# A change to a kernel

A Trainium2 kernel in raw Bass. Each change is traced through the code before it is run; then its result is given, and at the end why.

## The inputs

From the reference program:

~~~python
kernel_name = 'mk_perceiver_d2_seqx_r8_8c9abf'
~~~

The reference program's inputs, by name, type and shape:

~~~text
x: float32 [8, 32, 512]
ctx_4096: float32 [8, 512, 512]
L0_xattn_W_lin1: float32 [64, 256]
L0_xattn_b_lin1: float32 [64]
L0_xattn_W_lin2: float32 [64, 256]
L0_xattn_b_lin2: float32 [64]
L0_xattn_W_conv1: float32 [32, 64]
L0_xattn_W_conv2: float32 [64, 64]
L0_xattn_W_conv3: float32 [32, 128]
L0_attn_Wq: float32 [512, 4096]
L0_attn_bq: float32 [4096]
L0_attn_Wk: float32 [512, 4096]
L0_attn_bk: float32 [4096]
L0_attn_Wv: float32 [512, 4096]
L0_attn_bv: float32 [4096]
L0_attn_Wo: float32 [4096, 512]
L0_attn_bo: float32 [512]
L0_attn_gq: float32 [4096]
L0_attn_gk: float32 [4096]
L0_ffn_U1: float32 [512, 128]
L0_ffn_V1: float32 [128, 2752]
L0_ffn_U2: float32 [1376, 128]
L0_ffn_V2: float32 [128, 512]
L0_ffn_b1: float32 [2752]
L0_ffn_b2: float32 [512]
L1_xattn_Wq: float32 [512, 512]
L1_xattn_Wk: float32 [512, 128]
L1_xattn_Wv: float32 [512, 128]
L1_xattn_Wo: float32 [512, 512]
L1_attn_Lambda_ri: float32 [64, 2]
L1_attn_p_ri: float32 [64, 2]
L1_attn_q_ri: float32 [64, 2]
L1_attn_Vc_ri: float32 [64, 64, 2]
L1_attn_Ct_ri: float32 [1, 64, 2]
L1_attn_Bp: float32 [64, 1]
L1_attn_D: float32 [1]
L1_attn_log_step: float32 [1]
L1_ffn_w1: float32 [1792, 512]
L1_ffn_mean_w1: float32 [1792, 512]
L1_ffn_w2: float32 [512, 1792]
L1_ffn_mean_w2: float32 [512, 1792]
L1_ffn_w3: float32 [1792, 512]
L1_ffn_mean_w3: float32 [1792, 512]
~~~

## The kernel

This version passes the check below. Parts that the changes do not touch are left out, as marked.

~~~python
from contextlib import ExitStack
import numpy as np
import concourse.bass as bass
from concourse import mybir
F32 = mybir.dt.float32
F16 = mybir.dt.float16
BF16 = mybir.dt.bfloat16
I32 = mybir.dt.int32
ALU = mybir.AluOpType
ACT = mybir.ActivationFunctionType
AX = mybir.AxisListType
P = 128
B, C, N = 8, 32, 512
ROWS = B * C
RT = ROWS // P
KC = N // P
QB = P // C
METHODS = 4
WIN = 10
NUM_BITS = 10
CONSTANTS = ("ident", "identb", "iota", "headmask", "mask", "mask0", "times", "kvmask")
class Steps:
    def __init__(self, eng, sem, base=0):
        self.eng, self.sem, self.base, self.n = eng, sem, base, 0
    def __call__(self, ins):
        self.n += 1
        ins.then_inc(self.sem, 1)
        self.eng.wait_ge(self.sem, self.base + self.n)
# ... lines 29 to 38 left out
class Scope:
    def __init__(self, nc, name):
        self.nc, self.name, self.stack = nc, name, ExitStack()
# ... lines 42 to 48 left out
    def sb(self, name, shape, dt=F32):
        return self.stack.enter_context(self.nc.sbuf_tensor(f"{self.name}_{name}", shape, dt))
# ... lines 51 to 58 left out
    def sem(self, name):
        handle = self.nc.alloc_semaphore(f"{self.name}_{name}")
        USED.append(handle)
        return handle
def phase_setup(nc, T, D):
    with Scope(nc, "setup") as s:
        loaded = s.sem("loaded")
        with nc.Block() as block:
            @block.sync
            def _(sp):
                sp.dma_start(T["x"][:], D["x"].rearrange("b c n -> (b c) n").rearrange("(t p) n -> p t n", p=P)).then_inc(loaded, 16)
                for name in CONSTANTS:
                    sp.dma_start(T[name][:], D[name]).then_inc(loaded, 16)
                sp.wait_ge(loaded, 16 * (1 + len(CONSTANTS)))
            @block.vector
            def _(dve):
                nc.vector.memset(T["ones"][:], 1.0)
def phase_layernorm(nc, T, name, early=None):
    with Scope(nc, name) as s:
# ... lines 78 to 84 left out
        step, var_ready, std_ready, xn_ready, turn_ready = (s.sem(n) for n in ("step", "var", "std", "xn", "turn"))
        with nc.Block() as block:
            @block.sync
            def _(sp):
                if early:
                    early(sp)
            @block.vector
            def _(dve):
# ... lines 93 to 100 left out
                for t in range(RT):
                    nc.vector.tensor_scalar(T["xn"][:, t, :], T["x"][:, t, :], mv[:, t, 0:1], rstd[:, t:t + 1],
                                            ALU.subtract, ALU.mult).then_inc(xn_ready, 1)
# ... lines 104 to 106 left out
            def _(act):
                act.wait_ge(var_ready, 1)
                nc.scalar.activation(std[:], var[:], ACT.Sqrt).then_inc(std_ready, 1)
                act.wait_ge(turn_ready, 2)
                nc.scalar.copy(T["xnT"][:, :, P:2 * P], turned[1][:].rearrange("p (c r) -> p c r", c=KC))
            @block.tensor
            def _(pe):
                for t in range(RT):
                    pe.wait_ge(xn_ready, t + 1)
                    for c in range(KC):
                        last = nc.tensor.transpose(turned[t][:, c * P:(c + 1) * P], T["xn"][:, t, c * P:(c + 1) * P], T["ident"][:])
                    last.then_inc(turn_ready, 1)
class ContextKV:
    def __init__(self, nc, s, D):
        self.nc, self.D = nc, D
        self.wk, self.wv = s.sb("wk", [P, KC, P]), s.sb("wv", [P, KC, P])
        self.ctxT = [s.sb(f"ctxT{u}", [P, KC, N]) for u in range(2)]
        self.kT = [s.sb(f"kT{u}", [P, N]) for u in range(2)]
        self.val = [s.sb(f"val{u}", [P, N]) for u in range(2)]
        self.kP = [s.ps(f"kp{u}", [P, N]) for u in range(2)]
        self.vP = [s.ps(f"vp{u}", [P, N]) for u in range(2)]
        self.weights_in, self.made, self.copied = s.sem("kvw"), s.sem("kvmade"), s.sem("kvcopied")
        self.ctx_in = [s.sem(f"ctxin{u}") for u in range(2)]
        self.stored = [s.sem(f"kvstored{u}") for u in range(2)]
    def move(self, sp):
        D = self.D
        for w, name in ((self.wk, "xWk"), (self.wv, "xWv")):
            sp.dma_start(w[:], D[name].rearrange("(c p) n -> p c n", p=P)).then_inc(self.weights_in, 16)
        def load(b, u):
            sp.dma_start(self.ctxT[u][:], D["ctxT"][:, bass.ds(b * N, N)].rearrange("(c p) n -> p c n", p=P)
                         ).then_inc(self.ctx_in[u], 16)
# ... lines 138 to 143 left out
        with sp.Fori(0, B // 2 - 1) as j:
            for u in range(2):
                sp.wait_ge(self.made, j * 2 + (u + 1))
                load(j * 2 + (u + 2), u)
                sp.wait_ge(self.copied, j * 2 + (u + 1))
                store(j * 2 + u, u)
        for b in range(B - 2, B):
            sp.wait_ge(self.copied, b + 1)
# ... lines 152 to 154 left out
    def multiply(self, pe, b, u, nth, first=False):
        nc = self.nc
        pe.wait_ge(self.ctx_in[u], nth * 16 + 16)
        if not first:
            pe.wait_ge(self.copied, b - 1)
# ... lines 160 to 165 left out
        mm.then_inc(self.made, 1)
# ... lines 167 to 176 left out
    def evacuate(self, act, b, u, nth, first=False):
        act.wait_ge(self.made, b + 1)
# ... lines 179 to 181 left out
        self.nc.scalar.copy(self.val[u][:], self.vP[u][:]).then_inc(self.copied, 1)
# ... lines 183 to 191 left out
def phase_sort(nc, T, D):
    with Scope(nc, "sort") as s:
# ... lines 194 to 215 left out
        order = s.sb("order", [P, METHODS * B, KC])
# ... lines 217 to 220 left out
        (step, loaded, low_ready, low_out, low_in, key_ready, keyT_ready, turned, keys_out, lstep, earlier_ready) = (
            s.sem(n) for n in ("step", "loaded", "low", "lowout", "lowin", "key", "keyT", "turned", "keysout", "lstep", "earlier"))
        keys_in = [s.sem(f"keysin{m}") for m in range(METHODS)]
        signed, tied = s.sem("signed"), s.sem("tied")
# ... lines 225 to 227 left out
        with nc.Block() as block:
            @block.sync
            def _(sp):
                for c in range(3):
                    sp.dma_start(rows[c * B:(c + 1) * B, :], D["ctx_4096"][:, c, :]).then_inc(loaded, 16)
                sp.dma_start(pts[:], D["pts"].rearrange("p (c t) -> p c t", t=KC)).then_inc(loaded, 16)
                context.move(sp)
            @block.gpsimd
            def _(pool):
                go = Steps(pool, lstep)
                go(nc.gpsimd.memset(earlier[:], 1.0))
                go(nc.gpsimd.memset(later[:], 1.0))
                go(nc.gpsimd.affine_select(out=earlier[:], in_=earlier[:], compare_op=ALU.is_gt, fill=0.0, base=0,
                                           pattern=[[P, KC], [-1, N]], channel_multiplier=1))
                go(nc.gpsimd.affine_select(out=later[:], in_=later[:], compare_op=ALU.is_gt, fill=0.0, base=0,
                                           pattern=[[-P, KC], [1, N]], channel_multiplier=-1))
                nc.gpsimd.tensor_tensor(earlier[:], earlier[:], later[:], ALU.subtract).then_inc(earlier_ready, 1)
            @block.tensor
            def _(pe):
                context.multiply_most(pe)
                pe.wait_ge(key_ready, 1)
                nc.tensor.transpose(keyP[:], key[:].bitcast(F32), T["ident"][:]).then_inc(turned, 1)
                context.multiply_rest(pe)
            @block.scalar
            def _(act):
# ... lines 253 to 255 left out
                act.dma_start(lowB[:], bass.AP(low_d.tensor, 0, [[0, P], [2, 3 * B], [1, 2]])).then_inc(low_in, 16)
# ... lines 257 to 261 left out
                for m in range(METHODS):
                    act.dma_start(keysB[:, m * w:(m + 1) * w],
                                  bass.AP(keys_d.tensor, m * w, [[0, P], [1, w]])).then_inc(keys_in[m], 16)
                act.sem_inc(signed, KC)
                for m in range(METHODS):
                    act.wait_ge(keys_in[m], 16)
                    with act.Fori(0, B) as b:
                        for t in range(KC):
                            act.wait_ge(signed, b * KC + (m * B * KC + t + 1))
                            nc.scalar.activation(signs[t][:], keysB[:, bass.ds(b * N + m * w, N)], ACT.Sign, scale=-1.0,
                                                 bias=key[:].bitcast(F32)[:, bass.ds(b * KC + (m * B * KC + t), 1)],
                                                 accum_out=order[:, bass.ds(b + m * B, 1), t]).then_inc(signed, 1)
# ... lines 274 to 276 left out
            def _(dve):
                go = Steps(dve, step)
# ... lines 279 to 283 left out
                go(vec.tensor_tensor(high[R, 0:1], high[R, 0:1], low[R, 0:1], ALU.subtract))
# ... lines 285 to 289 left out
                go(vec.tensor_tensor(v[:], pts[:], lowB[:, :, 0:1].to_broadcast(shape), ALU.subtract))
# ... lines 291 to 294 left out
                go(vec.tensor_tensor(vf[:], vf[:], over[:], ALU.subtract))
# ... lines 296 to 343 left out
                for m in range(METHODS):
                    dve.wait_ge(keys_in[m], 16)
                    with dve.Fori(0, B) as b:
                        for t in range(KC):
                            dve.wait_ge(tied, b * KC + (m * B * KC + t + 1))
                            vec.scalar_tensor_tensor(out=equals[t][:], in0=keysB[:, bass.ds(b * N + m * B * N, N)],
                                                     scalar=keyF[:, bass.ds(b * KC + (m * B * KC + t), 1)],
                                                     in1=earlier[:, t, :], op0=ALU.is_equal, op1=ALU.mult,
                                                     accum_out=ties[:, bass.ds(b + m * B, 1), t]).then_inc(tied, 1)
                dve.wait_ge(tied, (METHODS * B + 1) * KC)
                dve.wait_ge(signed, (METHODS * B + 1) * KC)
                go(vec.tensor_tensor(order[:], order[:], ties[:], ALU.add))
                go(vec.tensor_scalar(T["rank"][:].rearrange("p (a t) -> p a t", t=KC), order[:], float(N - 1), 0.5,
                                     ALU.add, ALU.mult))
BLK = 12
SPAN = BLK + WIN - 1
PAD = WIN // 2
BLOCKS = -(-N // BLK)
NP = BLOCKS * BLK
EXT = 528
HEADS = 4
PERM = ((2, 0, 3, 1), (1, 3, 0, 2))
SCORE_LAG, EXP_LAG, SUM_LAG, TURN_LAG, OUT_LAG, ADD_LAG = 1, 2, 3, 4, 5, 6
UNROLL = 4
def phase_turn(nc, T, src, dst, name):
    with Scope(nc, name) as s:
        turned = [s.ps(f"turned{t}", [P, KC * P]) for t in range(RT)]
        turn_ready = s.sem("turn")
        with nc.Block() as block:
            @block.tensor
            def _(pe):
                for t in range(RT):
                    for c in range(KC):
                        last = nc.tensor.transpose(turned[t][:, c * P:(c + 1) * P], T[src][:, t, c * P:(c + 1) * P], T["ident"][:])
                    last.then_inc(turn_ready, 1)
            @block.vector
            def _(dve):
                dve.wait_ge(turn_ready, 1)
                nc.vector.tensor_copy(T[dst][:, :, 0:P], turned[0][:].rearrange("p (c r) -> p c r", c=KC))
            @block.scalar
# ... lines 384 to 399 stand in the diff
        with nc.Block() as block:
            @block.sync
            def _(sp):
                sp.dma_start(feat_d.rearrange("(t p n) -> p t n", p=P, n=N), T[src][:]).then_inc(feat_out, 16)
# ... lines 404 to 412 stand in the diff
                nc.gpsimd.tensor_copy(ext[:, :, PAD + N:EXT], ext[:, :, PAD + N - 1:PAD + N].to_broadcast([P, B, EXT - PAD - N]))
            @block.vector
# ... lines 415 to 429 stand in the diff
                                dve.wait_ge(place_used, pair * (2 * MT) + (u * MT + i + 1))
                                vec.tensor_scalar(place[i % RING][:], W["iota"][:],
                                                  T["rank"][:, bass.ds((b * KC) + (m * B * KC + t), 1)], None,
                                                  ALU.is_equal).then_inc(place_ready, 1)
            @block.tensor
            def _(pe):
# ... lines 436 to 470 stand in the diff
        wd = s.sb("wd", [P, HEADS, O])
        F16c = s.sb("F16c", [P, B, N], F16)
        FR = s.sb("FR", [P, B, N])
        high = s.sb("high", [P, B, EXT], F16)
        wp = s.ps("wp", [P, 2 * O + 1])
# ... lines 476 to 494 stand in the diff
                        nc.tensor.matmul(wp[m * C:(m + 1) * C, half * O:(half + 1) * O],
                                         lin[:, at:at + METHODS * (C - 1) + 1:METHODS], convT[:, 0:O], start=True, stop=True)
                nc.tensor.matmul(wp[:, 2 * O:2 * O + 1], convT[:], bl[:], start=True, stop=True).then_inc(made, 1)
                pe.wait_ge(split, 1)
                i = 0
                for g in range(NG):
                    for h in range(HEADS):
                        if i >= 2:
                            pe.wait_ge(copied, i - 1)
                        for r in range(PER):
                            rows = slice(r * O, (r + 1) * O)
                            b = g * PER + r
                            nc.tensor.matmul(vp[i % 2][rows, :], wd[:, h, :], ext[:, b, 0:N], start=True, stop=True)
                            mm = nc.tensor.matmul(vq[i % 2][rows, :], wd[:, h, :], ext[:, b, N:EXT], start=True, stop=True)
                        mm.then_inc(done, 1)
                        i += 1
                pe.wait_ge(rounded, 1)
                for g in range(NG):
                    if g >= 2:
                        pe.wait_ge(own_copied, g - 1)
                    for r in range(PER):
                        rows = slice(r * O, (r + 1) * O)
                        b = g * PER + r
                        nc.tensor.matmul(cp[g % 2][rows, :], wc[:], FR[:, b, :], start=True, stop=False)
                        mm = nc.tensor.matmul(cp[g % 2][rows, :], wdn[:], F4[:, b, 0:N], start=False, stop=True)
                    mm.then_inc(own_made, 1)
            @block.vector
            def _(dve):
                vec = nc.vector
                go = Steps(dve, step)
                dve.wait_ge(made, 1)
                go(vec.tensor_copy(bias[:], wp[:, 2 * O:2 * O + 1]))
                go(vec.tensor_copy(wc[:], wp[:, 0:O]))
                go(vec.tensor_scalar(wdn[:], wp[:, O:2 * O], -1.0, None, ALU.mult))
                for h in range(HEADS):
                    go(vec.tensor_scalar(wd[:, h, :], wp[:, O:2 * O], T["headmask"][:, h:h + 1], None, ALU.mult))
                vec.memset(W["own"][:, :, N:NP], 0.0).then_inc(split, 1)
# ... lines 532 to 534 left out
                vec.tensor_tensor(W["lo"][:], ext[:], high[:], ALU.subtract)
                for g in range(NG):
                    dve.wait_ge(own_made, g + 1)
                    vec.tensor_scalar(W["own"][:, g, 0:N], cp[g % 2][:], bias[:], None, ALU.add).then_inc(own_copied, 1)
            @block.scalar
            def _(act):
                i = 0
                for g in range(NG):
                    for h in range(HEADS):
                        act.wait_ge(done, i + 1)
                        nc.scalar.copy(W["VT"][:, g, h, 0:N], vp[i % 2][:])
                        nc.scalar.copy(W["VT"][:, g, h, N:EXT], vq[i % 2][:]).then_inc(copied, 1)
                        i += 1
def phase_window_attention(nc, T, D, W, O, name):
    G = O // C
    PER = P // O
    NG = B // PER
    M = BLK * WIN
    K = HEADS * SPAN
    S = QB * K
    HC = QB * HEADS
    ext, F4 = W["ext"], W["F4"]
# ... lines 557 to 560 left out
    with Scope(nc, name) as s:
        diff = [s.sb(f"diff{u}", [P, QB, BLK, WIN], F16) for u in range(2)]
        centred = [s.sb(f"centred{u}", [M, QB, HEADS, SPAN]) for u in range(UNROLL)]
        prob = [s.sb(f"prob{u}", [M, QB, HEADS, SPAN]) for u in range(UNROLL)]
        pnorm = [s.sb(f"pnorm{u}", [M, QB, HEADS, SPAN]) for u in range(2)]
# ... lines 566 to 568 left out
        probT = [s.sb(f"probT{u}", [K, QB * M]) for u in range(2)]
# ... lines 570 to 572 left out
        halves = {part: s.sb(part, [P, QB, HEADS, EXT], F16) for part in ("hi", "lo")}
# ... lines 574 to 579 left out
        best = W["new"]
        scoreP = [s.ps(f"score{u}", [M, QB, HEADS, SPAN]) for u in range(2)]
        probP = [s.ps(f"prob_t{u}", [K, QB * M]) for u in range(2)]
        vP = [s.ps(f"v_t{u}", [K, G * P]) for u in range(2)]
        outP = [s.ps(f"outp{u}", [P, G, M]) for u in range(2)]
        (diff_ready, score_ready, sub_done, exp_done, inv_done, norm_done, win_ready, turned, copied, out_ready, added,
         top_done, sum_done, pstep, var_ready, std_ready, mult_done) = (
            s.sem(n) for n in ("diff", "score", "sub", "exp", "inv", "norm", "win", "turned", "copied", "outr", "added",
                               "top", "sum", "pstep", "var", "std", "mult"))
        def ticks(eng, body, before=None, after=None):
            for q in range(B // QB):
                if before:
                    before(q)
# ... lines 593 to 595 left out
                with eng.Fori(0, rounds) as j:
# ... lines 597 to 608 left out
        high_ready, low_ready, counted = s.sem("high"), s.sem("low"), s.sem("counted")
        with nc.Block() as block:
            @block.gpsimd
            def _(pool):
                def windows_minus_centre(q, t, u):
# ... lines 614 to 616 left out
                    e = ext[:, q * QB:(q + 1) * QB, bass.ds(k * BLK, BLK)]
                    spread = bass.AP(e.tensor, e.offset, [list(x) for x in e.ap] + [[1, WIN]])
                    f = F4[:, q * QB:(q + 1) * QB, bass.ds(k * BLK, BLK)]
                    ins = nc.gpsimd.tensor_tensor(diff[u][:], spread, f.unsqueeze(3).to_broadcast([P, QB, BLK, WIN]),
                                                  ALU.subtract)
                    if isinstance(t, int) and t == 0:
                        go = Steps(pool, pstep, q * 2 * PAD)
                        for n in range(PAD):
                            go(ins)
                            w = n + PAD
                            e0 = ext[:, q * QB:(q + 1) * QB, PAD:PAD + w]
                            last = ext[:, q * QB:(q + 1) * QB, PAD + w:PAD + w + 1]
                            own = F4[:, q * QB:(q + 1) * QB, n:n + 1]
# ... lines 630 to 651 left out
            def _(pe):
# ... lines 653 to 667 left out
                def turn(q, t, u):
# ... lines 669 to 671 left out
                    if later(q, t, TURN_LAG):
                        pe.wait_ge(copied, (q * BLOCKS - 1) * 2 + k * 2)
# ... lines 674 to 680 left out
                def weigh(q, t, u):
                    k = block_of(t, OUT_LAG)
                    pe.wait_ge(copied, (q * BLOCKS + 1) * 2 + k * 2)
                    if later(q, t, OUT_LAG):
                        pe.wait_ge(added, q * BLOCKS - 1 + k)
                    for r in range(QB):
                        g, at = r // PER, (r % PER) * O
# ... lines 688 to 697 left out
                def before(q):
# ... lines 699 to 702 left out
            def _(act):
# ... lines 704 to 709 left out
                def take_window(q, t, u):
# ... lines 711 to 713 left out
                    nc.scalar.copy(vwin[u][:], W["VT"][:, q * G:(q + 1) * G, :, bass.ds(k * BLK, SPAN)]).then_inc(win_ready, 1)
                def bring(q, t, u):
# ... lines 716 to 719 left out
                    nc.scalar.copy(probT[u][:], probP[u][:]).then_inc(copied, 1)
                    nc.scalar.copy(vT[u][:], vP[u][:]).then_inc(copied, 1)
# ... lines 722 to 738 left out
            def _(dve):
# ... lines 740 to 745 left out
                def shift(q, t, u, ring):
# ... lines 747 to 750 left out
                    vec.tensor_tensor(centred[ring][:].rearrange("p b h w -> p (b h) w"),
                                      scoreP[u][:].rearrange("p b h w -> p (b h) w"),
                                      top[u][:].unsqueeze(2).to_broadcast([M, HC, SPAN]), ALU.subtract).then_inc(sub_done, 1)
# ... lines 754 to 768 left out
                def add_own(q, t, u):
# ... lines 770 to 773 left out
                    own = W["own"][:, q * G:(q + 1) * G, bass.ds(k * BLK, BLK)].unsqueeze(3).to_broadcast([P, G, BLK, WIN])
                    vec.tensor_tensor(H[:, :, bass.ds(k * M, M)].rearrange("p g (n i) -> p g n i", i=WIN),
                                      outP[u][:].rearrange("p g (n i) -> p g n i", i=WIN), own, ALU.add).then_inc(added, 1)
# ... lines 777 to 792 left out
                def rest(q):
# ... lines 794 to 805 left out
                dve.wait_ge(counted, B // QB)
                tail = s.sem("tail")
# ... lines 808 to 818 left out
def phase_conv3(nc, T, D, f1, f2):
    with Scope(nc, "conv3") as s:
# ... lines 821 to 829 left out
        cleared, loaded, made, var_ready, std_ready, step = (s.sem(n) for n in ("clear", "loaded", "made", "var", "std", "step"))
        wt = D["conv3T"]
        with nc.Block() as block:
            @block.vector
            def _(dve):
# ... lines 835 to 839 left out
                for t in range(RT):
                    dve.wait_ge(made, t + 1)
# ... lines 842 to 853 left out
            def _(act):
                act.wait_ge(var_ready, 1)
                nc.scalar.activation(std[:], var[:], ACT.Sqrt).then_inc(std_ready, 1)
            @block.sync
            def _(sp):
                sp.wait_ge(cleared, 3)
                for r in range(QB):
                    d = slice(r * C, (r + 1) * C)
                    sp.dma_start(w0[d, d], wt[0:C, :]).then_inc(loaded, 16)
                    sp.dma_start(w1[d, d], wt[C:2 * C, :]).then_inc(loaded, 16)
                    h = (r % 2) * 64
                    sp.dma_start(w2[h:h + 64, r // 2, d], wt[2 * C:4 * C, :]).then_inc(loaded, 16)
            @block.tensor
            def _(pe):
                pe.wait_ge(loaded, 16 * 3 * QB)
                for t in range(RT):
                    nc.tensor.matmul(acc[t][:], w0[:], T["xn"][:, t, :], start=True, stop=False)
                    nc.tensor.matmul(acc[t][:], w1[:], f1[:, t, :], start=False, stop=False)
                    nc.tensor.matmul(acc[t][:], w2[:, 0, :], f2[:, 2 * t, :], start=False, stop=False)
                    nc.tensor.matmul(acc[t][:], w2[:, 1, :], f2[:, 2 * t + 1, :], start=False, stop=True).then_inc(made, 1)
QH, HD = 32, 128
INNER = QH * HD
def phase_self_attention(nc, T, D):
    with Scope(nc, "attn") as s:
# ... lines 878 to 885 left out
        w_in = [s.sem(f"win{u}") for u in range(2)]
        loaded, qk_made, v_made, qk_used, v_used, squared, summed, scaled, cleared = (
            s.sem(n) for n in ("loaded", "qk", "v", "qkused", "vused", "squared", "summed", "scaled", "clear"))
        def load(sp, h, u):
            for name, dst in (("Wq", wq), ("Wk", wk), ("Wv", wv)):
                sp.dma_start(dst[u][:], D[name][:, bass.ds(h * HD, HD)].rearrange("(c p) n -> p c n", p=P)
                             ).then_inc(w_in[u], 16)
# ... lines 893 to 898 left out
        with Scope(nc, "proj") as ph:
            qP, kP = ([ph.ps(f"{n}p{u}", [P, ROWS]) for u in range(2)] for n in "qk")
            vP = [ph.ps(f"vp{u}", [P, RT, HD]) for u in range(2)]
            with nc.Block() as block:
                @block.sync
                def _(sp):
                    with sp.Fori(0, QH // 2 - 1) as j:
                        for u in range(2):
                            sp.wait_ge(v_made, j * 2 + (u + 1))
                            load(sp, j * 2 + (u + 2), u)
# ... lines 909 to 931 left out
                def _(pool):
                    nc.gpsimd.memset(attT[:], 0.0)
                @block.scalar
                def _(act):
                    act.wait_ge(loaded, 16 * 5)
                    def head(h, u, first):
# ... lines 938 to 944 left out
                        nc.scalar.copy(v[:, :, bass.ds(h * HD, HD)], vP[u][:]).then_inc(v_used, 1)
# ... lines 946 to 951 left out
                def _(dve):
# ... lines 953 to 956 left out
                    def head(h, u):
                        dve.wait_ge(qk_made, h * 2 + 2)
                        dve.wait_ge(squared, h * 2 + 2)
                        for src, dst, bias, gain in ((qP, qT, bq, gq), (kP, kT, bk, gk)):
                            vec.tensor_scalar(dst[:, bass.ds(h, 1), :], src[u][:].unsqueeze(1), bias[:, bass.ds(h, 1)],
                                              gain[:, bass.ds(h, 1)], ALU.add, ALU.mult).then_inc(qk_used, 1)
# ... lines 963 to 968 left out
        with Scope(nc, "att2") as ph:
# ... lines 970 to 978 left out
            rms_made, rms_ready, root_ready, score_made, centred, exp_done, step, turned = (
                ph.sem(n) for n in ("rmsm", "rmsr", "root", "score", "centred", "exp", "step", "turned"))
            with nc.Block() as block:
                @block.tensor
                def _(pe):
# ... lines 984 to 990 left out
                    for t in range(RT):
                        for h in range(QH):
                            for r in range(QB):
                                at = slice(t * P + r * C, t * P + (r + 1) * C)
# ... lines 995 to 1027 left out
                def _(act):
                    act.wait_ge(rms_ready, 1)
                    nc.scalar.activation(std[:], rms[:], ACT.Sqrt).then_inc(root_ready, 1)
                    for i in range(4):
                        act.wait_ge(centred, i + 1)
                        a = att[:, i * HH:(i + 1) * HH, :]
                        nc.scalar.activation(a, a, ACT.Exp).then_inc(exp_done, 1)
        with Scope(nc, "att3") as po:
# ... lines 1036 to 1041 left out
            wo_in = [po.sem(f"woin{u}") for u in range(4)]
            kernel = StateKernel(nc, po, D, kT[:].rearrange("p h r -> p (h r)"))
            mixed, taken, wo_used, bo_in, ostep = (po.sem(n) for n in ("mixed", "taken", "woused", "boin", "ostep"))
            with nc.Block() as block:
                @block.sync
                def _(sp):
                    sp.dma_start(bo[:], bass.AP(D["bo"].tensor, 0, [[0, P], [1, N]])).then_inc(bo_in, 16)
                    for u in range(4):
                        sp.dma_start(wo[u][:], D["Wo"][u * P:(u + 1) * P, :]).then_inc(wo_in[u], 16)
                    kernel.load(sp)
                    with sp.Fori(0, QH // 4 - 1) as j:
                        for u in range(4):
                            sp.wait_ge(wo_used, j * 4 + (u + 1))
                            sp.dma_start(wo[u][:], D["Wo"][bass.ds(j * (4 * P) + (u + 4) * P, P), :]).then_inc(wo_in[u], 16)
                    kernel.store(sp)
# ... lines 1057 to 1079 left out
                def _(act):
                    kernel.step_size(act)
# ... lines 1082 to 1097 left out
FF, RANK = 1376, 128
FCH = -(-FF // P)
def phase_lowrank_ffn(nc, T, D):
    with Scope(nc, "ffn0") as s:
# ... lines 1102 to 1111 left out
        loaded, p_made, p_taken, g_made, g_act, hid_ready, z_used, z_made, z_taken, o_made, step = (
            s.sem(n) for n in ("loaded", "pm", "pt", "gm", "ga", "hid", "zu", "zm", "zt", "om", "step"))
        size = [min(P, FF - j * P) for j in range(FCH)]
        def load(sp):
            tail = size[-1]
            for dst, src in ((u1[:], D["U1"].rearrange("(c p) n -> p c n", p=P)), (v1[:], D["V1"]),
                             (u2[:, 0:FCH - 1, :], D["U2"][0:(FCH - 1) * P, :].rearrange("(c p) n -> p c n", p=P)),
                             (u2[0:tail, FCH - 1, :], D["U2"][(FCH - 1) * P:FF, :]), (v2[:], D["V2"]),
                             (b1[:], D["b1"]), (b2[:], bass.AP(D["b2"].tensor, 0, [[0, P], [1, N]]))):
                sp.dma_start(dst, src).then_inc(loaded, 16)
# ... lines 1122 to 1126 left out
        with nc.Block() as block:
            @block.tensor
            def _(pe):
# ... lines 1130 to 1134 left out
                for j in range(FCH + 1):
                    if j < FCH:
                        if j >= 2:
                            pe.wait_ge(hid_ready, j - 1)
                        for half in range(2):
                            at = half * FF + j * P
# ... lines 1141 to 1151 left out
            def _(act):
                act.wait_ge(loaded, 16 * 7)
                for j in range(FCH):
                    act.wait_ge(g_made, j + 1)
                    if j >= 2:
                        act.wait_ge(hid_ready, j - 1)
                    nc.scalar.activation(act_g[j % 2][0:size[j], :], gP[j % 2][0:size[j], 0, :], ACT.Silu,
                                         bias=b1[0:size[j], 0, j:j + 1]).then_inc(g_act, 1)
# ... lines 1160 to 1178 left out
KVH, XD = 8, 16
# ... lines 1180 to 1184 left out
class BinaryWeights:
    def __init__(self, nc, keep, D):
        self.nc, self.D = nc, D
        self.base = keep.sb("base", [P, 3, WN])
        self.sign = keep.sb("sign", [P, 3, WN], mybir.dt.int8)
        self.sums = keep.sb("sums", [P, 3, B])
    def buffers(self, s):
        self.raw = [s.sb(f"raw{u}", [P, 3, PART]) for u in range(2)]
        self.size = s.sb("size", [P, PART], BF16)
        self.raw_in = [s.sem(f"rawin{u}") for u in range(2)]
        self.subbed, self.signed, self.sized = s.sem("subbed"), s.sem("signed"), s.sem("sized")
    def load(self, sp, b, u):
        cols = bass.ds(b * PART, PART)
        sp.dma_start(self.base[:, :, cols], self.D["fmean"][:, :, cols]).then_inc(self.raw_in[u], 16)
        sp.dma_start(self.raw[u][:], self.D["fw"][:, :, cols]).then_inc(self.raw_in[u], 16)
# ... lines 1200 to 1205 left out
    def subtract(self, pool, b, u, nth):
# ... lines 1207 to 1209 left out
    def size_of(self, act, b, u, i, first):
# ... lines 1211 to 1213 left out
        self.nc.scalar.activation(self.size[:], self.raw[u][:, i, :], ACT.Abs,
                                  accum_out=self.sums[:, i, bass.ds(b, 1)]).then_inc(self.sized, 1)
# ... lines 1216 to 1219 left out
def phase_cross_attention(nc, T, D, weights):
    SCH = N // P
    with Scope(nc, "cross") as s:
# ... lines 1223 to 1236 left out
        kv_in = [s.sem(f"kvin{u}") for u in range(2)]
        (loaded, q_made, q_taken, qb_ready, score_made, top_ready, exp_done, turned, turn_taken,
         mixed, inv_ready, outs_ready, out_turned, out_taken, final) = (
            s.sem(n) for n in ("loaded", "qm", "qt", "qb", "score", "top", "exp", "turned", "tt",
                               "mixed", "inv", "outs", "ot", "otk", "final"))
        def load(sp, b, u):
            for dst, name in ((kT[u][:].unsqueeze(1), "scratch_kT"), (val[u][:].rearrange("p s d -> p (s d)").unsqueeze(1), "scratch_v")):
                sp.dma_start(dst, D[name].rearrange("(b p n) -> p b n", p=P, n=N)[:, bass.ds(b, 1), :]).then_inc(kv_in[u], 16)
        def load_first(sp):
            for dst, src in ((wq[:], D["xWq"]), (wo[:], D["xWo"])):
                sp.dma_start(dst, src).then_inc(loaded, 16)
# ... lines 1248 to 1255 left out
        with nc.Block() as block:
            @block.sync
            def _(sp):
                with sp.Fori(0, B // 2 - 1) as j:
                    for u in range(2):
                        sp.wait_ge(mixed, j * (2 * KVH) + (u + 1) * KVH)
                        load(sp, j * 2 + (u + 2), u)
                        weights.load_again(sp, j * 2 + (u + 2), u)
                weights.loaded(sp)
            @block.tensor
            def _(pe):
# ... lines 1267 to 1289 left out
                def mix(b, u, g, early):
                    own, head = (u, g) if g >= 0 else (1 - u, g + KVH)
# ... lines 1292 to 1408 left out
class StateKernel:
    def __init__(self, nc, s, D, room):
        self.nc, self.D = nc, D
# ... lines 1412 to 1426 left out
        (self.loaded, self.b_made, self.step_ready, self.go_s, self.v8_ready, self.k_made, self.at_ready, self.row_made,
         self.row_ready, self.row_out, self.res_ready) = (
            s.sem(n) for n in ("s4loaded", "bm", "stepr", "gos", "v8", "km", "at", "rm", "rr", "ro", "res"))
    def load(self, sp):
        D = self.D
        def spread(name, n):
            return bass.AP(D[name].tensor, 0, [[0, P], [1, n]])
        for dst, src in ((self.g0[:].rearrange("p a n -> p (a n)"), spread("s4g0", 2 * N)), (self.cols[:], D["s4cols"]),
                         (self.pcol[:], D["s4p"]), (self.vc[:], D["s4vc"]), (self.bp[:], D["s4bp"]), (self.cT[:], D["s4c"]),
                         (self.ft[:], D["s4ft"]), (self.lstep[:], spread("s4step", 1))):
            sp.dma_start(dst, src).then_inc(self.loaded, 16)
# ... lines 1438 to 1463 left out
    def combine(self, dve):
        vec = self.nc.vector
        go = Steps(dve, self.go_s)
# ... lines 1467 to 1483 left out
        go(vec.scalar_tensor_tensor(out=self.v8[:, 0, :], in0=self.vri[:, 1, :], scalar=nupper, in1=self.prod[:, 0, :], op0=mul, op1=add))
        go(vec.tensor_scalar(self.prod[:, 1, :], self.vri[:, 1, :], lower, None, mul))
        vec.scalar_tensor_tensor(out=self.v8[:, 1, :], in0=self.vri[:, 0, :], scalar=upper, in1=self.prod[:, 1, :], op0=mul, op1=add
                                 ).then_inc(self.v8_ready, 1)
# ... lines 1488 to 1497 left out
        go(vec.scalar_tensor_tensor(out=self.tmp[:], in0=self.di[:], scalar=nupper, in1=self.tmp[:], op0=mul, op1=add))
# ... lines 1499 to 1526 left out
        at = self.c4[0][:], self.c4[1][:]
        times(at, (self.cT[:, :, 0], self.cT[:, :, 1]), z)
# ... lines 1529 to 1531 left out
def phase_state_space(nc, T, D):
    with Scope(nc, "s4") as s:
        dvec = s.sb("dvec", [P, 1])
        toep = s.sb("toep", [P, KC, N])
        loaded = s.sem("loaded")
        def load(sp):
            sp.dma_start(toep[:], bass.AP(D["scratch_kernel"].tensor, 0, [[1, P], [P, KC], [1, N]])).then_inc(loaded, 16)
            sp.dma_start(dvec[:], bass.AP(D["s4D"].tensor, 0, [[0, P], [1, 1]])).then_inc(loaded, 16)
        phase_layernorm(nc, T, "ln4", load)
        yP = [s.ps(f"y{t}", [P, N]) for t in range(RT)]
        y_made, go_s = s.sem("ym"), s.sem("go")
        with nc.Block() as block:
            @block.tensor
            def _(pe):
                pe.wait_ge(loaded, 32)
                for t in range(RT):
                    for c in range(KC):
                        mm = nc.tensor.matmul(yP[t][:], T["xnT"][:, c, t * P:(t + 1) * P], toep[:, c, :], start=(c == 0), stop=(c == KC - 1))
                    mm.then_inc(y_made, 1)
            @block.vector
            def _(dve):
                vec = nc.vector
                go = Steps(dve, go_s)
                dve.wait_ge(loaded, 32)
                for t in range(RT):
                    go(vec.scalar_tensor_tensor(out=T["x"][:, t, :], in0=T["xn"][:, t, :], scalar=dvec[:], in1=T["x"][:, t, :],
                                                op0=ALU.mult, op1=ALU.add))
                for t in range(RT):
                    dve.wait_ge(y_made, t + 1)
                    y = yP[t]
                    back = bass.AP(y.tensor, y.offset + N - 1, [list(y.ap[0]), [-1, N]])
                    go(vec.tensor_tensor(T["x"][:, t, :], back, T["x"][:, t, :], ALU.add))
def phase_binary_ffn(nc, T, weights):
    with Scope(nc, "ffn1") as s:
# ... lines 1566 to 1572 left out
        total_ready, sum_made, mean_ready, w_ready, g_made, g_act, hid_ready, o_used, step = (
            s.sem(n) for n in ("tot", "sm", "mr", "wr", "gm", "ga", "hid", "ou", "step"))
        W1, W3 = (weights.base[:, i, :].rearrange("p (c f) -> p c f", c=KC) for i in range(2))
        W2 = weights.base[:, 2, :].rearrange("p (c f) -> p c f", c=FIC)
        S1, S3 = (weights.sign[:, i, :].rearrange("p (c f) -> p c f", c=KC) for i in range(2))
        S2 = weights.sign[:, 2, :].rearrange("p (c f) -> p c f", c=FIC)
        with nc.Block() as block:
            @block.scalar
            def _(act):
                for j in range(FIC):
                    act.wait_ge(g_made, j + 1)
                    if j >= 2:
                        act.wait_ge(hid_ready, j - 1)
                    nc.scalar.activation(act_g[j % 2][:], gP[j % 2][:, 0, :], ACT.Silu).then_inc(g_act, 1)
# ... lines 1587 to 1608 left out
            def _(dve):
                vec = nc.vector
                vec.tensor_reduce(total[:], weights.sums[:], AX.X, ALU.add).then_inc(total_ready, 1)
# ... lines 1612 to 1625 left out
                    dve.wait_ge(g_act, j + 1)
                    if j >= 2:
                        dve.wait_ge(o_used, j - 1)
                    vec.tensor_tensor(hid[j % 2][:], gP[j % 2][:, 1, :], act_g[j % 2][:], ALU.mult).then_inc(hid_ready, 1)
                go = Steps(dve, step)
                dve.wait_ge(o_used, FIC)
                for t in range(RT):
                    go(vec.tensor_tensor(T["x"][:, t, :], oP[t][:], T["x"][:, t, :], ALU.add))
def phase_points(nc, T, D):
    with Scope(nc, "points") as s:
        T["rank"] = s.sb("rank", [P, METHODS * B * KC])
        phase_sort(nc, T, D)
        f1 = s.sb("f1", [P, 2, N])
        f2 = s.sb("f2", [P, 4, N])
        with Scope(nc, "win") as w:
            W = {"ext": w.sb("ext", [P, B, EXT]), "F4": w.sb("F4", [P, B, NP]), "iota": T["iota"]}
            for stage, (O, src, srcT, new) in enumerate(((C, "xn", "xnT", f1), (2 * C, "f1", "f1T", f2))):
                with Scope(nc, f"stage{stage}") as v:
                    if stage:
                        T["f1"] = f1
                        T["f1T"] = T["xnT"]
                        phase_turn(nc, T, "f1", "f1T", "turnf1")
                    NG = B * O // P
                    W["VT"] = v.sb("VT", [P, NG, HEADS, EXT])
# ... lines 1650 to 1657 stand in the diff
    USED.clear()
    with Scope(nc, "core") as s:
        T = {
            "x": s.sb("x", [P, RT, N]),
            "xn": s.sb("xn", [P, RT, N]),
            "xnT": s.sb("xnT", [P, KC, ROWS]),
            "ident": s.sb("ident", [P, P]),
            "identb": s.sb("identb", [P, P], BF16),
            "ones": s.sb("ones", [P, P]),
            "iota": s.sb("iota", [P, N], F16),
            "headmask": s.sb("headmask", [P, HEADS]),
            "mask": s.sb("mask", [BLK * WIN, QB * HEADS * SPAN], BF16),
            "mask0": s.sb("mask0", [BLK * WIN, QB * HEADS * SPAN], BF16),
            "times": s.sb("times", [BLK * WIN, SPAN]),
            "kvmask": s.sb("kvmask", [P, KVH]),
        }
        phase_setup(nc, T, D)
        phase_layernorm(nc, T, "ln0")
        phase_points(nc, T, D)
        renew_semaphores(nc)
        phase_self_attention(nc, T, D)
        phase_lowrank_ffn(nc, T, D)
        keep = s.enter(Scope(nc, "binary"))
        weights = BinaryWeights(nc, keep, D)
        phase_cross_attention(nc, T, D, weights)
        phase_state_space(nc, T, D)
        phase_layernorm(nc, T, "ln5")
        phase_binary_ffn(nc, T, weights)
        with Scope(nc, "out") as o:
            stored = o.sem("stored")
            with nc.Block() as block:
                @block.sync
                def _(sp):
                    sp.dma_start(D["out"].rearrange("b c n -> (b c) n").rearrange("(t p) n -> p t n", p=P), T["x"][:]).then_inc(stored, 16)
                    sp.wait_ge(stored, 16)
def window_constants():
# ... lines 1694 to 1703 left out
    masks = np.broadcast_to(masks, (2, BLK, WIN, QB * HEADS, SPAN)).reshape(2, BLK * WIN, -1)
# ... lines 1705 to 1766 left out
    D = {}
# ... lines 1768 to 1770 left out
        D[name] = nc.dram_tensor(f"in_{name}_dram", v.shape, _mybir.dt.from_np(v.dtype), kind="ExternalInput").ap()
    for name, n in scratch.items():
        D[name] = nc.dram_tensor(name, [n], _mybir.dt.float32, kind="Internal").ap()
# ... lines 1774 to 1777 left out
~~~

## The check

Each version is built for the chip and then run in the instruction-level simulator with its race detector on. The run must end, and the outputs must be finite and agree with the reference within bounds. A version can fail by a data race, a semaphore race, a deadlock, NaN or inf, wrong values, a read of memory that it has not written, or a refusal by the build. The simulator fills memory that was never written with NaN and refuses most reads of bytes that still belong to an earlier tile.

## Change 1, to the kernel above

~~~diff
--- before.py
+++ after.py
@@ -384,16 +384,17 @@
             def _(act):
                 act.wait_ge(turn_ready, 2)
                 nc.scalar.copy(T[dst][:, :, P:2 * P], turned[1][:].rearrange("p (c r) -> p c r", c=KC))
-def phase_order(nc, T, D, src, srcT, W, name):
+def phase_order(nc, T, D, src, srcT, W, name, load_weights):
     with Scope(nc, name) as s:
         feat_d = D[f"scratch_{name}"]
-        piece = [s.sb(f"piece{u}", [P, 3, KC, C], BF16) for u in range(2)]
-        rest = [s.sb(f"rest{u}", [P, KC, C]) for u in range(2)]
+        piece = [s.sb(f"piece{t}", [P, 3, KC, P], BF16) for t in range(RT)]
+        rest = [s.sb(f"rest{t}", [P, 2, KC, P]) for t in range(RT)]
+        own = [s.sb(f"own{u}", [P, 3, KC, C], BF16) for u in range(2)]
         RING = 8
         place = [s.sb(f"place{u}", [P, N], BF16) for u in range(RING)]
         ordered = [s.ps(f"ordered{u}", [P, N]) for u in range(2)]
-        piece_ready, place_ready, place_used, order_out, step = (
-            s.sem(n) for n in ("piece", "place", "used", "out", "step"))
+        piece_ready, rest_ready, own_ready, place_ready, place_used, order_out = (
+            s.sem(n) for n in ("piece", "rest", "ownready", "place", "used", "out"))
         feat_out, feat_in, pad_step = s.sem("featout"), s.sem("featin"), s.sem("pad")
         ext, F4 = W["ext"], W["F4"]
         MT = METHODS * KC
@@ -404,9 +405,30 @@
                 sp.wait_ge(feat_out, 16)
                 for m in range(METHODS):
                     sp.dma_start(F4[m * C:(m + 1) * C, :, 0:N], feat_d.rearrange("(b c n) -> c b n", c=C, n=N)).then_inc(feat_in, 16)
+                load_weights(sp)
                 sp.wait_ge(feat_in, 16 * METHODS)
             @block.gpsimd
             def _(pool):
+                def rests(t):
+                    for k in range(2):
+                        pool.wait_ge(piece_ready, t * 3 + k + 1)
+                        before = T[srcT][:, :, t * P:(t + 1) * P] if k == 0 else rest[t][:, 0]
+                        nc.gpsimd.tensor_tensor(rest[t][:, k], before, piece[t][:, k], ALU.subtract).then_inc(rest_ready, 1)
+                    pool.wait_ge(piece_ready, t * 3 + 3)
+                def pick(t, j, u):
+                    at = bass.ds(j * (2 * C) + u * C, C)
+                    nc.gpsimd.tensor_copy(own[u][:], piece[t][:, :, :, at]).then_inc(own_ready, 1)
+                for t in range(RT):
+                    rests(t)
+                    if t == 0:
+                        for u in range(2):
+                            pick(t, 0, u)
+                for t in range(RT):
+                    ahead = 1 if t == 0 else 0
+                    with pool.Fori(0, QB // 2 - ahead) as j:
+                        for u in range(2):
+                            pool.wait_ge(order_out, j * 2 + (t * QB + ahead * 2 + u + 1))
+                            pick(t, j + ahead, u)
                 nc.gpsimd.memset(F4[:, :, N:NP], 0.0)
                 nc.gpsimd.memset(ext[:, :, 0:PAD], 0.0)
                 pool.wait_ge(order_out, B + 2)
@@ -415,15 +437,8 @@
             def _(dve):
                 vec = nc.vector
                 with dve.Fori(0, B // 2) as pair:
-                    go = Steps(dve, step, pair * 8)
                     for u in range(2):
                         b = pair * 2 + u
-                        f = T[srcT][:, :, bass.ds(b * C, C)]
-                        go(vec.tensor_copy(piece[u][:, 0], f))
-                        go(vec.tensor_tensor(rest[u][:], f, piece[u][:, 0], ALU.subtract))
-                        go(vec.tensor_copy(piece[u][:, 1], rest[u][:]))
-                        go(vec.tensor_tensor(rest[u][:], rest[u][:], piece[u][:, 1], ALU.subtract))
-                        vec.tensor_copy(piece[u][:, 2], rest[u][:]).then_inc(piece_ready, 1)
                         for t in range(KC):
                             for m in range(METHODS):
                                 i = t * METHODS + m
@@ -436,35 +451,52 @@
                 pe.sem_inc(place_used, RING)
                 with pe.Fori(0, B // 2) as pair:
                     for u in range(2):
-                        pe.wait_ge(piece_ready, pair * 2 + (u + 1))
+                        pe.wait_ge(own_ready, pair * 2 + (u + 1))
                         pe.wait_ge(order_out, pair * 2 + (u + 1))
                         for t in range(KC):
                             for m in range(METHODS):
                                 i = t * METHODS + m
                                 pe.wait_ge(place_ready, pair * (2 * MT) + (u * MT + i + 1))
                                 for k in range(3):
-                                    mm = nc.tensor.matmul(ordered[u][m * C:(m + 1) * C, :], piece[u][:, k, t, :],
+                                    mm = nc.tensor.matmul(ordered[u][m * C:(m + 1) * C, :], own[u][:, k, t, :],
                                                           place[i % RING][:], start=(t == 0 and k == 0),
                                                           stop=(t == KC - 1 and k == 2))
                                 mm.then_inc(place_used, 1)
             @block.scalar
             def _(act):
                 act.sem_inc(order_out, 2)
+                for t in range(RT):
+                    for k in range(3):
+                        if k:
+                            act.wait_ge(rest_ready, t * 2 + k)
+                        before = T[srcT][:, :, t * P:(t + 1) * P] if k == 0 else rest[t][:, k - 1]
+                        nc.scalar.copy(piece[t][:, k], before).then_inc(piece_ready, 1)
                 with act.Fori(0, B // 2) as pair:
                     for u in range(2):
                         act.wait_ge(place_used, pair * (2 * MT) + (RING + (u + 1) * MT))
                         nc.scalar.copy(ext[:, bass.ds(pair * 2 + u, 1), PAD:PAD + N],
                                        ordered[u][:].unsqueeze(1)).then_inc(order_out, 1)
-def phase_window_weights(nc, T, D, W, which, O, name):
+class WindowWeights:
+    def __init__(self, s, D, which, O):
+        self.D, self.which, self.O = D, which, O
+        self.lin = s.sb("lin", [64, 256])
+        self.convT = s.sb("convT", [64, P])
+        self.bl = s.sb("bl", [64, 1])
+        self.loaded = s.sem("loaded")
+    def load(self, sp):
+        D, which, O = self.D, self.which, self.O
+        sp.dma_start(self.lin[:], D[f"lin{which}"]).then_inc(self.loaded, 16)
+        for r in range(P // O):
+            sp.dma_start(self.convT[:, r * O:(r + 1) * O], D[f"convT{which}"]).then_inc(self.loaded, 16)
+        sp.dma_start(self.bl[:], D[f"blin{which}"].rearrange("(p o) -> p o", o=1)).then_inc(self.loaded, 16)
+def phase_window_weights(nc, T, D, W, which, O, L, name):
     perm = PERM[which]
     G = O // C
     PER = P // O
     NG = B // PER
     ext, F4 = W["ext"], W["F4"]
     with Scope(nc, name) as s:
-        lin = s.sb("lin", [64, 256])
-        convT = s.sb("convT", [64, P])
-        bl = s.sb("bl", [64, 1])
+        lin, convT, bl = L.lin, L.convT, L.bl
         bias = s.sb("bias", [P, 1])
         wc = s.sb("wc", [P, O])
         wdn = s.sb("wdn", [P, O])
@@ -476,19 +508,13 @@
         vp = [s.ps(f"vp{u}", [P, N]) for u in range(2)]
         vq = [s.ps(f"vq{u}", [P, EXT - N]) for u in range(2)]
         cp = [s.ps(f"cp{u}", [P, N]) for u in range(2)]
-        loaded, made, split, done, copied, own_made, own_copied, step = (
-            s.sem(n) for n in ("loaded", "made", "split", "done", "copied", "ownmade", "owncopied", "step"))
+        made, split, done, copied, own_made, own_copied, step = (
+            s.sem(n) for n in ("made", "split", "done", "copied", "ownmade", "owncopied", "step"))
         rounded = s.sem("rounded")
         with nc.Block() as block:
-            @block.sync
-            def _(sp):
-                sp.dma_start(lin[:], D[f"lin{which}"]).then_inc(loaded, 16)
-                for r in range(PER):
-                    sp.dma_start(convT[:, r * O:(r + 1) * O], D[f"convT{which}"]).then_inc(loaded, 16)
-                sp.dma_start(bl[:], D[f"blin{which}"].rearrange("(p o) -> p o", o=1)).then_inc(loaded, 16)
             @block.tensor
             def _(pe):
-                pe.wait_ge(loaded, 16 * (2 + PER))
+                pe.wait_ge(L.loaded, 16 * (2 + PER))
                 for half in range(2):
                     for m in range(METHODS):
                         at = half * (METHODS * C) + perm.index(m)
@@ -1650,8 +1676,10 @@
                     W["own"] = v.sb("own", [P, NG, NP])
                     W["lo"] = v.sb("lo", [P, B, EXT], F16)
                     W["new"] = new
-                    phase_order(nc, T, D, src, srcT, W, f"order{stage}")
-                    phase_window_weights(nc, T, D, W, stage, O, f"weights{stage}")
+                    with Scope(nc, f"lin{stage}") as l:
+                        weights = WindowWeights(l, D, stage, O)
+                        phase_order(nc, T, D, src, srcT, W, f"order{stage}", weights.load)
+                        phase_window_weights(nc, T, D, W, stage, O, weights, f"weights{stage}")
                     phase_window_attention(nc, T, D, W, O, f"attend{stage}")
         phase_conv3(nc, T, D, f1, f2)
 def build(nc, D):
~~~

### Trace

1. The diff, hunk by hunk.
 - `phase_order` head: new argument `load_weights`; `piece[t]` is [P,3,KC,P] bf16 for t=0,1; `rest[t]` is [P,2,KC,P] fp32; `own[u]` is [P,3,KC,C] bf16. Semaphore `step` goes; `rest_ready` and `own_ready` come.
 - Sync: `load_weights(sp)` before the `feat_in` wait.
 - Pool: `rests`, `pick` and a Fori per t, before the F4 and ext memsets.
 - Vector: the split into pieces and its `Steps` are removed.
 - Tensor: waits `own_ready` and reads `own[u]`.
 - Scalar: six copies into `piece` before its loop.
 - `WindowWeights` holds lin, convT, bl and `loaded`; the weights phase loses its sync block and waits on `L.loaded`.
 - `phase_points`: scope `lin{stage}` encloses order and weights.

2. The splitting handshake, t=0. ACT k=0 copies `T[srcT][:, :, 0:128]` to `piece[0][:,0]`, making `piece_ready` 1. Pool waits `t*3+k+1` = 1 and writes `rest[0][:,0]`, making `rest_ready` 1. ACT k=1 waits `t*2+k` = 1 and copies `rest[0][:,0]`, so `piece_ready` is 2. Pool waits 2 and writes `rest[0][:,1]`, so `rest_ready` is 2. ACT k=2 waits 2 and copies `rest[0][:, 1]`, so `piece_ready` is 3. Pool waits 3. For t=1 ACT produces 4, 5, 6 and waits 3, 4; Pool waits 4, 5, 6 and produces 3, 4. No cycle forms, since each wait names a value the other side already owes.

3. Is Pool's read of `rest[t][:, 0]` at k=1 a same-engine read after write without a wait? The Trainium skill warns that consecutive Pool instructions are no barrier between Q7 cores. Here the wait is `piece_ready` ≥ t*3+2, an increment which ACT issues only after `rest_ready` ≥ t*2+1, the completion of that very write. The read also stays in each core's own partitions. Ordered.

4. Are the values those of the old split? Old: p0 = bf16(f), r = f−p0, p1 = bf16(r), r' = r−p1, p2 = bf16(r'). New: the same chain, with both remainders kept apart. ACT reads `rest[:,0]`, then Pool reads it too and writes only `[:,1]`; no overwrite occurs. ScalarE computes in fp32 internally and the output is bf16 in SBUF; Pool touches SBUF only. Shapes: [P,4,128] on all operands.

5. `pick` indices. Static calls: t=0, j=0, u=0,1 give columns 0 and 32 of `piece[0]`: batches 0, 1. Loop t=0: `ahead`=1, Fori(0,1), j=0: `pick(0, 1, u)` gives columns 64 and 96, batches 2, 3; end 96+32=128, in bounds. Loop t=1: `ahead`=0, Fori(0,2): columns 0,32,64,96 of `piece[1]`, batches 4 to 7. Original `f` was `bass.ds(b * C, C)` of 256 columns, so batch b sits in half b//4 at (b%4)*32. The mapping agrees, and `own_ready` counts 1 to 8 in batch order. The copy has three free dims on both sides, [3,4,32].

6. Can `pick` overwrite `own[u]` while PE still reads it? Batch 2 waits `0*2 + (0 + 2 + 0 + 1)` = 3. `order_out` is 2 after ACT's `sem_inc`, 3 after the evacuation of batch 0. That evacuation waited `place_used` ≥ 8+16 = 24, i.e. all 16 groups of batch 0, whose increments sit on the matmuls. Batch 3 waits 4. For t=1: batch 4 waits 5 (batch 2 evacuated), batch 5 waits 6, batch 6 waits 7, batch 7 waits 8 (batch 5 evacuated). Each is exactly b+1, with b−2 finished. Safe.

7. Is the read side covered? PE waits `own_ready` ≥ b+1 before its first use of `own[u]`, and the increment is on the Pool copy itself. Pool copies of batches 0, 1 follow `pool.wait_ge(piece_ready, 3)`; batches 4 to 7 follow the wait for 6 in `rests(1)`. All three pieces are written by then.

8. Deadlock over the whole block: ACT must finish six copies before evacuating. Those need Pool's `rests(0)`, two unconditional picks and `rests(1)`, none of which waits on `order_out`. Then PE batch 0 needs `own_ready` 1, `order_out` 1 and `place_ready`. DVE fills the ring of 8 on `place_used` = 8 from `pe.sem_inc`, then continues as PE consumes. PE batch 2 needs `own_ready` 3, hence `order_out` 3, which batch 0 alone provides. Batch 7 likewise reaches. Pool then passes `order_out` ≥ B+2 = 10, since 2+8 arrive.

9. DVE without its pieces: what did `Steps` guard? Only `rest` and `piece`, both gone from that engine. The place writes wait `place_used` at pair*32+u*16+i+1: at n=8 it is 9, one use of slot 0. The rank columns were finished in the sort phase. Nothing printed still names `step` or `f` there.

10. Pool's later work: `memset(F4[:, :, N:NP])` is disjoint from the DMA columns 0:N; `memset(ext[:, :, 0:PAD])` is disjoint from ACT's PAD:PAD+N. Moving them later crosses no reader inside this block. The copy of column PAD+N−1 still follows `order_out` ≥ 10.

11. Source bytes now read by Pool and ACT: stage 0 takes `xnT` from ln0, stage 1 takes `T["f1T"]`, which is xnT rewritten by `phase_turn` in a previous Block. The old DVE read depended on the same end of block, with other engines; Blocks separate phases for every engine in the passing code (ACT writes half of xnT and DVE read it with no semaphore).

12. Weights prefetch. Who writes lin, convT, bl? `WindowWeights.load`: 1 + P//O + 1 DMAs of 16. Stage 0: 6×16 = 96; stage 1: 4×16 = 64. PE waits `16 * (2 + PER)` with PER = P//O: 96, 64, the full count, so shared increments are unambiguous. The DMAs may be in flight past the order block, but the tiles and `loaded` belong to scope `lin{stage}`, which outlives both phases, so no later tile takes those bytes. Printed readers are PE matmuls only; lines 532 to 534 are left out and cannot be judged.

13. Space in stage 1 during order: constants about 16 KB, rank/f1/f2 12.8 KB, ext+F4 33.4 KB, VT/own/lo 50.5 KB, lin 1.5 KB, order 6144+8192+1536+8192 = 24 KB; about 138 KB, far under 208 KiB. The weights phase held lin before as well, and attention starts after `lin` closes. Semaphores grow by one per stage. Tensor and semaphore names carry their scopes, so `order0_own0` and `stage0_own` differ.

14. Weighing: no fault was found. The riskiest new access is Pool's overwrite of `own[u]` under PE's matmuls, closed by `pool.wait_ge(order_out, j * 2 + (t * QB + ahead * 2 + u + 1))`. Left over are the unseen lines and a one-trip Fori. The forecast is that the check will be passed.

Verdict before the run: it passes the check (chance of passing: 88 in 100).

### Result

The version passed the check.

## Why change 1 passed

A near version deadlocked:

~~~text
DeadlockException: Deadlock detected!
simulate(): machine quiescent with 7 timeline(s) still parked — deadlock:
  Core 0: PL waits for ACT, ACT waits for PL.
  The program has branches, so an instruction said to be still to come may never run.
  Core 0: PL is stuck at I-11565 (FusedRegOps, just before kernel.py:421): order0_out (Sem136) is 2 and must be >= 3. ACT I-2082 (TensorCopy, kernel.py:467) would add 1, but comes 6 instructions after I-2069, where ACT is stuck; 1 more instruction would add to it.
[cut]
~~~

From that version to this one:

~~~diff
--- before.py
+++ after.py
@@ -410,5 +410,5 @@
             @block.gpsimd
             def _(pool):
-                for t in range(RT):
+                def rests(t):
                     for k in range(2):
                         pool.wait_ge(piece_ready, t * 3 + k + 1)
@@ -416,8 +416,18 @@
                         nc.gpsimd.tensor_tensor(rest[t][:, k], before, piece[t][:, k], ALU.subtract).then_inc(rest_ready, 1)
                     pool.wait_ge(piece_ready, t * 3 + 3)
-                    with pool.Fori(0, QB // 2) as j:
+                def pick(t, j, u):
+                    at = bass.ds(j * (2 * C) + u * C, C)
+                    nc.gpsimd.tensor_copy(own[u][:], piece[t][:, :, :, at]).then_inc(own_ready, 1)
+                for t in range(RT):
+                    rests(t)
+                    if t == 0:
                         for u in range(2):
-                            pool.wait_ge(order_out, j * 2 + (t * QB + u + 1))
-                            nc.gpsimd.tensor_copy(own[u][:], piece[t][:, :, :, bass.ds(j * (2 * C) + u * C, C)]).then_inc(own_ready, 1)
+                            pick(t, 0, u)
+                for t in range(RT):
+                    ahead = 1 if t == 0 else 0
+                    with pool.Fori(0, QB // 2 - ahead) as j:
+                        for u in range(2):
+                            pool.wait_ge(order_out, j * 2 + (t * QB + ahead * 2 + u + 1))
+                            pick(t, j + ahead, u)
                 nc.gpsimd.memset(F4[:, :, N:NP], 0.0)
                 nc.gpsimd.memset(ext[:, :, 0:PAD], 0.0)
~~~

The easiest place to break was Pool's order of work against ACT's. ACT makes all six `piece` copies, for both values of `t`, before its evacuation loop, and its k=1 copy for t=1 waits `rest_ready` ≥ 3, which only Pool's `rests(1)` gives. `order_out` starts at 2 and reaches 3 only with the first evacuation. So Pool must finish `rests(1)` before it waits for 3. The passing version does: the first `for t in range(RT):` runs `rests(t)` and two picks with no `order_out` wait, and the waits begin in the second loop at 3.

The near version put the loop with `pool.wait_ge(order_out, j * 2 + (t * QB + u + 1))` inside the same pass over `t`. At t=0 its waits are 1, 2, 3, 4. The first two pass; the third needs an evacuation. The message matches: PL is stuck with `order0_out` at 2 and needs 3, and I-2082 on ACT would add 1 but lies behind I-2069. ACT's wait there is likely `rest_ready` ≥ 3; the printed part does not name it. The rule comes from the code and the message: each queue stays at its unmet wait. The reuse of `own[u]` stays guarded: batch b waits b+1, after batch b−2 is evacuated.

On a chip. No chip run of this version is shown, and a pass in the simulator leaves that open.

The trace in hindsight. The forecast was right. Step 8 decided it: ACT's six copies need only `rests(0)`, "two unconditional picks and `rests(1)`", none of which waits on `order_out`. That is exactly the point where the near version stopped. Recounted and confirmed: `rest_ready` waits 1 to 4, picks for batches 2 to 7 waiting 3 to 8, `order_out` ending at 10, weight loads 96 and 64, and about 138 KB in stage 1. Step 14 named the overwrite of `own[u]` as the riskiest access; it is guarded by the line quoted there. The pass settles, in the simulator, the doubt about the one-trip Fori and the unseen readers of step 12.

To carry over. When split work moves to two engines that hand pieces back and forth, check that every hand-off the consumer needs before its main loop is issued before the producer's first wait on that loop's output, counting the semaphore's initial credits.
